# A change to a kernel

A Trainium2 kernel in raw Bass. Each change is traced through the code before it is run; then its result is given, and at the end why.

## The kernel

This version passes the check below. Parts that the changes do not touch are left out, as marked.

~~~python
from contextlib import ExitStack
from itertools import accumulate
import concourse.bass as bass
from concourse import mybir
F32 = mybir.dt.float32
BF16 = mybir.dt.bfloat16
F32R = mybir.dt.float32r
ALU = mybir.AluOpType
ACT = mybir.ActivationFunctionType
AX_X = mybir.AxisListType.X
P = 128
BANK = 512
EPS = 1e-5
HEADS = 16
class Chain:
    def __init__(self, engine, sem, done=0):
        self.engine, self.sem, self.done = engine, sem, done
    def __call__(self, instruction):
        self.done = self.done + 1
        instruction.then_inc(self.sem, 1)
        self.engine.wait_ge(self.sem, self.done)
def attention_and_butterfly_ffn(nc, x, w_qkv, b_qk_columns, b_v, w_exp, b_exp, up_planes, up_bias_columns, down_planes,
                                w_con_t, b_con, down_bias, out):
    B, N, D = x.shape
    HD = D // HEADS
    KD = D // P
    TILES = B * N // P
    CT = BANK // P
    CHUNKS = TILES // CT
    HID = w_exp.shape[1]
    HT = HID // P
    STAGES = up_planes.shape[0]
    PAIRS = HID // 2
    QB = 2048
    SUPER = B * N * HEADS // QB
    QG = QB // BANK
    QT = QB // P
    KT = N // P
    PARTS = 2
    ROWS = 3 * HD
    VW = 32
    MAX_PARTS = 2
    HALF_N = N // 2
    HALF_P = P // 2
    UNITS = KT // 2
    EXPS = QG * KT
    PIECES = N // BANK
    TILES_ALL = SUPER * QT
    UNITS_ALL = SUPER * UNITS
    TURN_TILE = 2
    AHEAD = QT + 5
    COLUMNS = PIECES - 1
    PAIRS_OF_TILE = PIECES // 2
    PAIRED = QT + TURN_TILE
    WEIGHT_OPS = 36
    LOWEST = -3.4e38
    q_dram = nc.dram_tensor("q_parts", [PARTS, B * D, N], F32, kind="Internal").ap()
    k_dram = nc.dram_tensor("k_parts", [PARTS, B * D, N], F32, kind="Internal").ap()
    diff_dram = nc.dram_tensor("k_difference_parts", [PARTS, B * D, BANK], F32, kind="Internal").ap()
    v_dram = nc.dram_tensor("v_columns", [B * HEADS, P, KT, HD], F32, kind="Internal").ap()
    xnt_dram = nc.dram_tensor("xn_transposed", [P, KD, B * N], F32, kind="Internal").ap()
    x_tiles = x.rearrange("b (t p) d -> p (b t) d", p=P)
    out_tiles = out.rearrange("b (t p) d -> p (b t) d", p=P)
    with ExitStack() as ctx:
        before_ffn = ctx.enter_context(ExitStack())
        def sb(name, shape, dt=F32, until=ctx):
            return until.enter_context(nc.sbuf_tensor(name, shape, dt))
        def sem(name):
            return ctx.enter_context(nc.semaphore(name))
        psum = ctx.enter_context(nc.psum_tensor("psum", [P, 8, BANK], F32))
        y = sb("y", [P, TILES, D])
        ident = sb("ident", [P, P])
        ident_bf = sb("ident_bf", [P, P], BF16)
        one = sb("one", [1, 2])
        warm = sb("warm", [1, 2])
        w_up = sb("w_up", [P, 3, HID])
        w_down_t = sb("w_down_t", [P, KD, HID])
        planes = sb("planes", [P, 2, 4, PAIRS], until=before_ffn)
        fold = sb("fold", [P, 3, PAIRS], until=before_ffn)
        q_rows = [sb("q_rows0", [P, QB], F32R, until=before_ffn)]
        k_rows = [sb("k_rows0", [P, HALF_N], F32R, until=before_ffn)]
        k_diff = [sb("k_diff0", [P, BANK], F32R, until=before_ffn)]
        prepare = ctx.enter_context(ExitStack())
        def row(vector, n=P):
            return vector.rearrange("(a d) -> a d", a=1).to_broadcast([n, vector.shape[0]])
        wqkv = sb("wqkv", [P, KD, 3 * D], until=prepare)
        bqk = sb("bqk", [P, 2 * KD], until=prepare)
        bv = sb("bv", [P, D], until=prepare)
        btail = sb("btail", [P, 2, D], until=prepare)
        stats = sb("stats", [P, 2 * CT, 6], until=prepare)
        mv = sb("mv", [P, 2 * CT, 2], until=prepare)
        std = sb("std", [P, 2, CT], until=prepare)
        rstd = sb("rstd", [P, 2, CT], until=prepare)
        eps = sb("eps", [P, 1], until=prepare)
        wait_slot = sb("wait_slot", [P, 1], until=prepare)
        xn = sb("xn", [P, 2 * CT, D], until=prepare)
        xnt = sb("xnt", [P, 2 * KD, BANK], until=prepare)
        v_sb = sb("v_sb", [P, 2 * HEADS, CT * HD], until=prepare)
        parts = sb("parts", [P, 2 * KD * PARTS, BANK], F32R, until=prepare)
        k_kept = sb("k_kept", [P, KD, BANK], until=prepare)
        diff_parts = sb("diff_parts", [P, KD * PARTS, BANK], F32R, until=prepare)
        s_q = [sem(f"q_rows_loaded{n}") for n in range(4)]
        s_k = [sem(f"k_rows_loaded{n}") for n in range(2)]
        LOADS, K_LOADS = 4, 6
        def load_q(sp, head, half, slot):
            rows = bass.ds(HD * head, HD)
            for lower in (0, HALF_P):
                for first, part, copies in ((0, 0, 2), (2, 1, 1)):
# ... lines 109 to 111 left out
        def load_k(sp, head, slot):
# ... lines 113 to 118 left out
            for first, count in ((0, 2), (2, 1)):
                lower = HALF_P + HD * first
                sp.dma_start(k_diff[slot][lower:lower + HD * count, :].bitcast(F32), diff_dram[0:count, rows, :])\
                  .then_inc(s_k[slot], 16)
        ps_xt, ps_qk, ps_v = psum[:, 0:2, :], psum[:, 2:6, :], psum[:, 6:8, :]
        s_w = sem("weights_loaded")
        s_ident = sem("ident_made")
        s_x = [sem(f"x_loaded{n}") for n in range(2)]
        s_moments = sem("moments_done")
        s_std = sem("std_done")
        s_rstd = sem("rstd_done")
        s_xn = sem("xn_done")
        s_res = sem("residual_bias_added")
        s_xt_ps = sem("xt_transposed")
        s_xt = sem("xt_copied")
        s_qk_ps = sem("qk_multiplied")
        s_high = sem("high_part_done")
        s_parts = sem("parts_done")
        s_kept = sem("k_kept")
        s_diff = sem("k_difference_done")
        s_diff_high = sem("k_difference_high_part")
        s_diff_low = sem("k_difference_split")
        s_diff_out = sem("k_difference_stored")
        s_v_ps = sem("v_multiplied")
        s_v = sem("v_done")
        s_parts_out = [sem(f"parts_stored{n}") for n in range(2 * KD)]
        s_v_out = [sem(f"v_stored{n}") for n in range(2)]
        s_xt_out = [sem(f"xt_stored{n}") for n in range(2)]
        def from_chunk(m):
            return ps_qk[:, m, :].rearrange("p (k t) -> p k t", t=QT) if m < KD else ps_qk[:, m, :]
        def in_chunk_order(m, dst):
            return dst.rearrange("p (t k) -> p k t", t=QT) if m < KD else dst
        def chunk_loop(step):
            for c in range(CHUNKS):
                step(c, c // 2, c % 2, min(c, 2), CHUNKS - c)
        IN_ROW = CHUNKS // B
        DIFF_FROM, DIFF_TO = IN_ROW - 2, IN_ROW - 1
        with nc.Block() as block:
            @block.gpsimd
            def _(pool):
                nc.gpsimd.memset(ident[:, :], 0.0).then_inc(s_ident, 1)
                nc.gpsimd.memset(ident_bf[:, :], 0.0).then_inc(s_ident, 1)
                nc.gpsimd.memset(one[:, :], 1.0).then_inc(s_ident, 1)
                nc.gpsimd.memset(eps[:, :], EPS).then_inc(s_ident, 1)
                pool.wait_ge(s_ident, 4)
                for m in (ident, ident_bf):
                    nc.gpsimd.affine_select(out=m[:, :], in_=m[:, :], compare_op=ALU.not_equal, fill=1.0,
                                            base=0, pattern=[[-1, P]], channel_multiplier=1).then_inc(s_ident, 1)
                pool.wait_ge(s_ident, 6)
                pool.wait_ge(s_w, 16 * 5)
                nc.gpsimd.tensor_tensor(btail[:, 0, :], btail[:, 0, :], btail[:, 1, :], ALU.add).then_inc(s_res, 1)
                pool.wait_ge(s_res, 1)
                tail_bias = btail[:, 0, :].unsqueeze(1).to_broadcast([P, CT, D])
                with pool.Fori(0, CHUNKS) as c:
                    pool.wait_ge(s_xn, CT * c + CT)
                    tiles = y[:, bass.ds(CT * c, CT), :]
                    nc.gpsimd.tensor_tensor(tiles, tiles, tail_bias, ALU.add).then_inc(s_res, 1)
            @block.sync
            def _(sp):
                sp.dma_start(y[:, 0:CT, :], x_tiles[:, 0:CT, :]).then_inc(s_x[0], 16)
                sp.dma_start(y[:, CT:2 * CT, :], x_tiles[:, CT:2 * CT, :]).then_inc(s_x[1], 16)
                sp.dma_start(wqkv[:, :, :], w_qkv.rearrange("(k p) n -> p k n", p=P)).then_inc(s_w, 16)
                sp.dma_start(bqk[:, :], b_qk_columns).then_inc(s_w, 16)
                sp.dma_start(bv[:, :], row(b_v)).then_inc(s_w, 16)
                sp.dma_start(btail[:, 0, :], row(b_con)).then_inc(s_w, 16)
                sp.dma_start(btail[:, 1, :], row(down_bias)).then_inc(s_w, 16)
                for c in range(2, 4):
                    sp.wait_ge(s_moments, 2 * CT * (c - 1))
                    sp.dma_start(y[:, CT * c:CT * c + CT, :], x_tiles[:, CT * c:CT * c + CT, :]).then_inc(s_x[c % 2], 16)
                def step(c, i, p, before, left):
                    if left == 4:
                        for m in range(2 * KD):
                            sp.wait_ge(s_parts_out[m], 16 * (CHUNKS // B))
                        sp.wait_ge(s_diff_out, 16 * KD)
                        load_k(sp, 0, 0)
                        load_q(sp, 0, 0, 0)
                    if left > 4:
                        sp.wait_ge(s_moments, 2 * CT * (c + 3))
                        sp.dma_start(y[:, bass.ds(CT * c + 4 * CT, CT), :],
                                     x_tiles[:, bass.ds(CT * c + 4 * CT, CT), :]).then_inc(s_x[p], 16)
                    b, of_row = c // (CHUNKS // B), c % (CHUNKS // B)
                    sp.wait_ge(s_xt, KD * c + KD)
                    sp.dma_start(xnt_dram[:, :, bass.ds(BANK * c, BANK)], xnt[:, KD * p:KD * p + KD, :]).then_inc(s_xt_out[p], 16)
                    for m in range(2 * KD):
                        sp.wait_ge(s_parts, 2 * KD * c + m + 1)
                        rows = bass.ds(D * b + P * (m % KD), P)
                        dst = (q_dram if m < KD else k_dram)[:, rows, bass.ds(BANK * of_row, BANK)]
                        sp.dma_start(dst.rearrange("n r k -> r n k"), parts[:, PARTS * m:PARTS * m + PARTS, :].bitcast(F32))\
                          .then_inc(s_parts_out[m], 16)
                    if of_row == DIFF_TO:
                        for k in range(KD):
                            sp.wait_ge(s_diff_low, KD * b + k + 1)
                            rows = bass.ds(D * b + P * k, P)
                            sp.dma_start(diff_dram[:, rows, :].rearrange("n r k -> r n k"),
                                         diff_parts[:, PARTS * k:PARTS * k + PARTS, :].bitcast(F32)).then_inc(s_diff_out, 16)
                    sp.wait_ge(s_v, 2 * c + 2)
                    dst = v_dram[bass.ds(HEADS * b, HEADS), :, bass.ds(CT * of_row, CT), :].rearrange("h p t d -> p h (t d)")
                    sp.dma_start(dst, v_sb[:, HEADS * p:HEADS * p + HEADS, :]).then_inc(s_v_out[p], 16)
                chunk_loop(step)
            @block.scalar
            def _(act):
                def deviation(c, p):
                    act.wait_ge(s_moments, 2 * CT * c + 2 * CT)
                    nc.scalar.activation(std[:, p, :], mv[:, CT * p:CT * p + CT, 1], ACT.Sqrt, bias=eps[:, :]).then_inc(s_std, 1)
                act.wait_ge(s_ident, 6)
                nc.scalar.activation(warm[0:1, 0:1], one[0:1, 0:1], ACT.Sqrt)
                deviation(0, 0)
                deviation(1, 1)
                act.wait_ge(s_xt_ps, 1)
                for k in range(KD):
                    nc.scalar.copy(xnt[:, k, :], ps_xt[:, k, :]).then_inc(s_xt, 1)
                act.wait_ge(s_w, 16 * 5)
                def step(c, i, p, before, left):
                    def copy_next(q):
                        act.wait_ge(s_xt_ps, c + 2)
                        if before:
                            act.wait_ge(s_xt_out[q], 16 * (i + p))
                            act.wait_ge(s_v_ps, 2 * c)
                        for k in range(KD):
                            nc.scalar.copy(xnt[:, KD * q + k, :], ps_xt[:, k, :]).then_inc(s_xt, 1)
                    for m in range(2 * KD):
                        if m == KD and left > 1:
                            copy_next(1 - p)
                        act.wait_ge(s_qk_ps, 2 * KD * c + m + 1)
                        if before:
                            act.wait_ge(s_parts_out[m], 16 * c)
                        nc.scalar.activation(in_chunk_order(m, parts[:, PARTS * m, :]), from_chunk(m),
                                             ACT.Identity, bias=bqk[:, m:m + 1]).then_inc(s_high, 1)
                    if left > 2:
                        deviation(c + 2, p)
                    b, of_row = c // IN_ROW, c % IN_ROW
                    if of_row == DIFF_TO:
                        for k in range(KD):
                            act.wait_ge(s_diff, KD * b + k + 1)
                            if b > 0:
                                act.wait_ge(s_diff_out, 16 * KD * b)
                            nc.scalar.copy(diff_parts[:, PARTS * k, :], k_kept[:, k, :]).then_inc(s_diff_high, 1)
                chunk_loop(step)
            @block.vector
            def _(dve):
                def x_tile(c, t):
                    return y[:, bass.ds(CT * c + t, 1), :].rearrange("p o d -> p (o d)")
                def moments(c, i, p, again=True):
                    dve.wait_ge(s_x[p], 16 * i + 16)
                    if again:
                        dve.wait_ge(s_xn, CT * c - CT)
                    for t in range(CT):
                        nc.vector.bn_stats(stats[:, CT * p + t, :], x_tile(c, t)).then_inc(s_moments, 1)
                    dve.wait_ge(s_moments, 2 * CT * c + CT)
                    nc.vector.memset(wait_slot[:, :], 0.0)
                    for t in range(CT):
                        nc.vector.bn_aggr(mv[:, CT * p + t, :], stats[:, CT * p + t, :]).then_inc(s_moments, 1)
                def normalise(c, p, again=True):
                    dve.wait_ge(s_std, c + 1)
                    if again:
                        dve.wait_ge(s_xt_ps, c - 1)
                    nc.vector.reciprocal(rstd[:, p, :], std[:, p, :]).then_inc(s_rstd, 1)
                    dve.wait_ge(s_rstd, c + 1)
                    for t in range(CT):
                        nc.vector.tensor_scalar(xn[:, CT * p + t, :], x_tile(c, t), mv[:, CT * p + t, 0:1],
                                                rstd[:, p, t:t + 1], ALU.subtract, ALU.mult).then_inc(s_xn, 1)
                for c in range(2):
                    moments(c, 0, c, again=False)
                    normalise(c, c, again=False)
                dve.wait_ge(s_w, 16 * 5)
                bv_pair = bv[:, :].unsqueeze(1).to_broadcast([P, 2, D]).rearrange("p t (h d) -> p t h d", d=HD)
                def low_part(c, m):
                    dve.wait_ge(s_high, 2 * KD * c + m + 1)
                    high = in_chunk_order(m, parts[:, PARTS * m, :].bitcast(F32))
                    nc.vector.scalar_tensor_tensor(in_chunk_order(m, parts[:, PARTS * m + 1, :]), from_chunk(m),
                                                   bqk[:, m:m + 1], high, ALU.add, ALU.subtract).then_inc(s_parts, 1)
                def step(c, i, p, before, left):
                    if left > 2:
                        moments(c + 2, i + 1, p)
                    for m in range(KD):
                        low_part(c, m)
                    if left > 2:
                        normalise(c + 2, p)
                    b, of_row = c // IN_ROW, c % IN_ROW
                    for m in range(KD, 2 * KD):
                        k = m - KD
                        if of_row == DIFF_FROM:
                            dve.wait_ge(s_high, 2 * KD * c + m + 1)
                            nc.vector.tensor_copy(k_kept[:, k, :], ps_qk[:, m, :]).then_inc(s_kept, 1)
                        if of_row == DIFF_TO:
                            dve.wait_ge(s_high, 2 * KD * c + m + 1)
                            dve.wait_ge(s_kept, KD * b + k + 1)
                            nc.vector.tensor_tensor(k_kept[:, k, :], k_kept[:, k, :], ps_qk[:, m, :], ALU.subtract).then_inc(s_diff, 1)
                        low_part(c, m)
                    if of_row == DIFF_TO:
                        for k in range(KD):
                            dve.wait_ge(s_diff_high, KD * b + k + 1)
                            nc.vector.tensor_tensor(diff_parts[:, PARTS * k + 1, :], k_kept[:, k, :],
                                                    diff_parts[:, PARTS * k, :].bitcast(F32), ALU.subtract).then_inc(s_diff_low, 1)
                    if before > 1:
                        dve.wait_ge(s_v_out[p], 16 * i)
                    for t in range(2):
                        dve.wait_ge(s_v_ps, 2 * c + t + 1)
                        dst = v_sb[:, HEADS * p:HEADS * p + HEADS, 2 * HD * t:2 * HD * t + 2 * HD]
                        nc.vector.tensor_tensor(dst.rearrange("p h (t d) -> p t h d", d=HD),
                                                ps_v[:, t, :].rearrange("p (t h d) -> p t h d", t=2, d=HD), bv_pair, ALU.add)\
                          .then_inc(s_v, 1)
                chunk_loop(step)
            @block.tensor
            def _(pe):
                def transposes(c, p, first=False):
                    pe.wait_ge(s_xn, CT * c + CT)
                    if not first:
                        pe.wait_ge(s_xt, KD * c)
                    for k in range(KD):
                        for t in range(CT):
                            last = nc.tensor.transpose(ps_xt[:, k, P * t:P * t + P],
                                                       xn[:, CT * p + t, P * k:P * k + P], ident[:, :])
                    last.then_inc(s_xt_ps, 1)
                pe.wait_ge(s_ident, 6)
                transposes(0, 0, first=True)
                pe.wait_ge(s_w, 16 * 5)
                def step(c, i, p, before, left):
                    pe.wait_ge(s_xt, KD * c + KD)
                    if before:
                        pe.wait_ge(s_parts, 2 * KD * c)
                    for m in range(2 * KD):
                        if m == KD and left > 1:
                            transposes(c + 1, 1 - p)
                        for k in range(KD):
                            last = nc.tensor.matmul(ps_qk[:, m, :], wqkv[:, k, P * m:P * m + P],
                                                    xnt[:, KD * p + k, :], start=(k == 0), stop=(k == KD - 1))
                        last.then_inc(s_qk_ps, 1)
                    if before:
                        pe.wait_ge(s_v, 2 * c)
                    for t in range(CT):
                        for k in range(KD):
                            last = nc.tensor.matmul(ps_v[:, t // 2, (t % 2) * D:(t % 2) * D + D],
                                                    xnt[:, KD * p + k, P * t:P * t + P],
                                                    wqkv[:, k, 2 * D:3 * D], start=(k == 0), stop=(k == KD - 1))
                        if t % 2:
                            last.then_inc(s_v_ps, 1)
                chunk_loop(step)
        prepare.close()
        probs = sb("probs", [P, 4, QG * BANK], until=before_ffn)
        v_cols = sb("v_cols", [P, 2 * KT, VW], until=before_ffn)
        q_rows += [sb(f"q_rows{n}", [P, QB], F32R, until=before_ffn) for n in range(1, 4)]
        k_rows += [sb("k_rows1", [P, HALF_N], F32R, until=before_ffn)]
        k_diff += [sb("k_diff1", [P, BANK], F32R, until=before_ffn)]
        o_t = sb("o_t", [P, QT, VW], until=before_ffn)
        maxima = sb("maxima", [P, 2, QT * COLUMNS], until=before_ffn)
        neg_max = sb("neg_max", [P, QT], until=before_ffn)
        neg_parts = sb("neg_parts", [P, MAX_PARTS * QT], BF16, until=before_ffn)
        neg_rows = sb("neg_rows", [MAX_PARTS * QT, P], F32R, until=before_ffn)
        recip = sb("recip", [P, QT], until=before_ffn)
        spill = sb("spill", [P, 2, BANK], until=before_ffn)
        merged = sb("merged", [P, BANK], BF16, until=before_ffn)
        ps_s = psum[:, 0:4, :]
        ps_max = psum[:, 4:7, :]
        ps_o = psum[:, 7, :]
        PIECE = [(1, 0), (1, 1), (0, 0), (1, 2), (0, 1), (0, 2), (1, 3), (0, 3)]
        DIFFERENCE, MERGED = 3, 6
        SCORE = [(r // 2 % 2, 2 * (r // 4) + r % 2) for r in range(2 * QG)]
        LAST_OF_HALF = [max(r for r in range(2 * QG) if SCORE[r][0] == h) for h in range(2)]
# ... lines 378 to 386 left out
        PAIR = [(1, 0), (0, 0), (1, 1), (0, 1)]
# ... lines 388 to 402 left out
        def region(n):
            return psum[:, bank_of[n], :]
        def spilled(n):
            return PAIRS_OF_TILE * PAIRED + n - PAIRED + 1
# ... lines 407 to 427 left out
        FIN = 3
        def wait_for_stores(engine):
            for m in range(2 * KD):
                engine.wait_ge(s_parts_out[m], 16 * CHUNKS)
            for p in range(2):
                engine.wait_ge(s_v_out[p], 16 * CHUNKS // 2)
                engine.wait_ge(s_xt_out[p], 16 * CHUNKS // 2)
        with nc.Block() as block:
            @block.gpsimd
            def _(pool):
# ... lines 438 to 451 left out
                def load_planes(n):
                    _, _, src, s = turns[n]
                    flat = src[s].rearrange("a b k -> (a b k)")
                    pool.dma_start(planes[:, n % 2, :, :].rearrange("p a k -> p (a k)"), row(flat)).then_inc(s_plane[n % 2], 16)
                def fold_weights(k):
                    n, r = rows_of_turns[k // 6]
# ... lines 458 to 461 left out
                    def plane(to, of):
                        index = 2 * of + to if down else 2 * to + of
                        return planes[:, n % 2, index, :].rearrange("p (n s) -> p n s", s=stride)
                    def tmp(q):
                        return fold[:, q, :].rearrange("p (n s) -> p n s", s=stride)
                    if k % 6 == 0:
                        if r == 0:
# ... lines 469 to 472 left out
                            pool.wait_ge(s_plane[n % 2], 16 * (n // 2 + 1))
                        nc.gpsimd.tensor_tensor(tmp(0), a, plane(0, 0), mult).then_inc(s_fold, 1)
                        chain.done += 1
                    if k % 6 == 1:
                        nc.gpsimd.tensor_tensor(tmp(1), b, plane(0, 1), mult).then_inc(s_fold, 1)
                        chain.done += 1
                    if k % 6 == 2:
# ... lines 480 to 499 left out
            def _(sp):
                def load_v(n, slot):
                    src = v_dram[bass.ds(n, 1), :, :, :].rearrange("o p t d -> (o p) t d")
                    sp.dma_start(v_cols[:, KT * slot:KT * slot + KT, 0:HD], src).then_inc(s_vc[slot], 16)
                def place_neg(m):
                    sp.wait_ge(s_region_free, vector_uses[use_of["neg", m]])
                    for lower in (0, HALF_P):
                        dst = q_rows[m % 4][lower + ROWS:lower + ROWS + MAX_PARTS, :].bitcast(F32)
                        sp.dma_start(dst, neg_rows[:, :].bitcast(F32)).then_inc(s_neg_in, 16)
                wait_for_stores(sp)
                load_q(sp, 0, 1, 1)
                sp.wait_ge(s_ones, 1)
                for slot in range(2):
                    for lower in (0, HALF_P):
                        dst = k_rows[slot][lower + ROWS:lower + ROWS + MAX_PARTS, :].bitcast(F32)
                        sp.dma_start(dst, probs[0:MAX_PARTS, 0, :]).then_inc(s_ones_in, 16)
                sp.wait_ge(s_set, 2)
                load_v(0, 0)
                place_neg(0)
                for s in range(SUPER):
                    head, more = s // 2 + 1, s + 2 < SUPER
                    if s > 0:
                        sp.wait_ge(s_exp, EXPS * s)
                    if more:
                        load_q(sp, head, s % 2, (s + 2) % 4)
                    if more and s % 2 == 0:
                        load_k(sp, head, head % 2)
                        if s > 0:
                            sp.wait_ge(s_pv, KT * s)
                        load_v(head, head % 2)
                    if s + 1 < SUPER:
                        place_neg(s + 1)
                sp.wait_ge(s_neg_in, 2 * 16 * SUPER)
                sp.wait_ge(s_ones_in, 16 * 4)
                for n in range(4):
                    sp.wait_ge(s_q[n], 16 * LOADS * SUPER // 4)
                for n in range(2):
                    sp.wait_ge(s_k[n], 16 * K_LOADS * SUPER // 4)
                    sp.wait_ge(s_vc[n], 16 * SUPER // 4)
            @block.scalar
            def _(act):
                def exp(u, r):
                    half, g = SCORE[r]
                    if g == 0 and u >= 2:
                        act.wait_ge(s_pv, 2 * (u - 2) + half + 1)
                    act.wait_ge(s_score, 2 * QG * u + r + 1)
                    nc.scalar.activation(probs[:, 2 * (u % 2) + half, BANK * g:BANK * g + BANK],
                                         ps_s[:, r % 4, :], ACT.Exp).then_inc(s_exp, 1)
                def minus_k():
                    wait_for_stores(act)
                    act.wait_ge(s_k[0], 16 * K_LOADS)
                    for lower in (0, HALF_P):
                        src, dst = (k[lower:lower + ROWS, :].rearrange("p (c two k) -> p c two k", two=2, k=BANK)[:, :, 1, :]
                                    for k in k_rows)
                        nc.scalar.activation(dst, src, ACT.Copy, scale=-1.0).then_inc(s_minus, 1)
                def rectify_pair(n, i):
                    nth = PAIRS_OF_TILE * n + i
                    act.wait_ge(s_diff_ps, nth + 1)
                    if nth >= QG:
                        act.wait_ge(s_region_free, vector_uses[use_of[(nth - QG) // PAIRS_OF_TILE, "second",
                                                                      (nth - QG) % PAIRS_OF_TILE]])
                    nc.scalar.activation(probs[:, 3, BANK * (nth % QG):BANK * (nth % QG) + BANK],
                                         region(use_of[n, "apart", i]), ACT.Relu).then_inc(s_spilled, 1)
                def rectify(n):
                    act.wait_ge(s_diff_ps, spilled(n))
                    if n >= PAIRED + 2:
                        act.wait_ge(s_region_free, vector_uses[use_of[n - 2, MERGED]])
                    nc.scalar.activation(spill[:, n % 2, :], region(use_of[n, DIFFERENCE]), ACT.Relu).then_inc(s_spilled, 1)
                minus_k()
                for n in range(PAIRED):
                    for i in range(PAIRS_OF_TILE):
                        rectify_pair(n, i)
                for n in range(PAIRED, AHEAD):
                    rectify(n)
                act.wait_ge(s_ones_in, 16 * 4)
                for r in range(QG):
                    exp(0, r)
                rectify(AHEAD)
                for r in range(QG, 2 * QG):
                    exp(0, r)
                for u in range(UNITS_ALL):
                    if u + 1 < UNITS_ALL:
                        for r in range(QG):
                            exp(u + 1, r)
                    if u + AHEAD + 1 < TILES_ALL:
                        rectify(u + AHEAD + 1)
                    if u + 1 < UNITS_ALL:
                        for r in range(QG, 2 * QG):
                            exp(u + 1, r)
            @block.vector
            def _(dve):
# ... lines 591 to 611 left out
                def negate(m):
                    dve.wait_ge(s_region_free, vector_uses[use_of[(QT - 1, "second", PAIRS_OF_TILE - 1) if m == 0 else
                                                                  (QT * m + QT - 1, PIECES - 1)]])
                    nc.vector.tensor_reduce(neg_max[:, :], maxima[:, m % 2, :].rearrange("p (t r) -> p t r", t=QT),
                                            axis=AX_X, op=ALU.max, negate=True).then_inc(s_fin, 1)
                def high_part(m):
                    dve.wait_ge(s_fin, FIN * m + 1)
                    nc.vector.tensor_copy(neg_parts[:, 0:QT], neg_max[:, :]).then_inc(s_fin, 1)
                def low_part(m):
                    dve.wait_ge(s_fin, FIN * m + 2)
                    nc.vector.tensor_tensor(neg_parts[:, QT:2 * QT], neg_max[:, :], neg_parts[:, 0:QT],
                                            ALU.subtract).then_inc(s_fin, 1)
                def copy_rows(m):
                    use = use_of["neg", m]
# ... lines 626 to 630 left out
                def turn(s):
                    dve.wait_ge(s_pv, KT * s + KT)
                    if s > 0:
                        dve.wait_ge(s_evac, s)
                    nc.vector.transpose(o_t[:, :, :].rearrange("p t v -> p (t v)"), ps_o).then_inc(s_o_free, 1)
                def invert(s):
                    dve.wait_ge(s_o_free, s + 1)
                    nc.vector.reciprocal(recip[:, :], o_t[:, :, HD]).then_inc(s_recip, 1)
# ... lines 639 to 663 left out
            def _(pe):
                def free_region(use):
                    before = use_before[use]
                    if before is not None and by_vector[before]:
                        pe.wait_ge(s_region_free, vector_uses[before])
                    if before is not None and by_scalar[before]:
                        pe.wait_ge(s_spilled, scalar_uses[before])
                def pairs(n, i):
                    m, t = divmod(n, QT)
                    if t == 0 and i == 0:
                        pe.wait_ge(s_q[m], 16 * LOADS)
                    for what, keys, second in (("apart", k_rows[0], 0), ("apart", k_rows[1], 1), ("second", k_rows[0], 1)):
                        for pair in (i, i + 1):
# ... lines 677 to 683 left out
                            if what == "second":
                                last.then_inc(s_region, 1)
                            elif keys is k_rows[1]:
                                last.then_inc(s_diff_ps, 1)
                def piece(n, j):
                    if j == DIFFERENCE:
# ... lines 690 to 703 left out
                def neg_to_rows(m):
                    use = use_of["neg", m]
                    pe.wait_ge(s_fin, FIN * (m + 1))
                    free_region(use)
                    turned = region(use)[0:MAX_PARTS * QT, 0:P // 2].bitcast(BF16)
                    nc.tensor.transpose(turned, neg_parts[:, :], ident_bf[:, :]).then_inc(s_region, 1)
                def score(u, r):
                    if u >= UNITS_ALL:
# ... lines 712 to 719 left out
                    nc.tensor.matmul(ps_s[:, r % 4, :], k_rows[s // 2 % 2][lower:lower + ROWS + MAX_PARTS, key:key + P],
                                     q_rows[s % 4][lower:lower + ROWS + MAX_PARTS, BANK * g:BANK * g + BANK],
                                     start=True, stop=True).then_inc(s_score, 1)
                def sums(u, half):
                    s, at = divmod(u, UNITS)
# ... lines 725 to 730 left out
                    for g in range(QG):
                        last = nc.tensor.matmul(ps_o[VW * g:VW * g + VW, :], v_cols[:, KT * (head % 2) + UNITS * half + at, :],
                                                probs[:, 2 * (u % 2) + half, BANK * g:BANK * g + BANK],
                                                start=(at == 0 and half == 0), stop=(at == UNITS - 1 and half == 1))
                    last.then_inc(s_pv, 1)
                pe.wait_ge(s_k[0], 16 * K_LOADS)
                pe.wait_ge(s_minus, 2)
# ... lines 738 to 809 left out
        def ffn_loop(engine, step):
            for p in range(2):
                step(p, 0, p, p == 0)
            with engine.Fori(1, CHUNKS // 2) as i:
                for p in range(2):
                    step(2 * i + p, i, p, False)
        with nc.Block() as block:
            @block.sync
            def _(sp):
                sp.dma_start(bias_up[:, 0, :], up_bias_columns).then_inc(s_bup, 16)
                def load(c, p):
                    sp.dma_start(xnt2[:, KD * p:KD * p + KD, :], xnt_dram[:, :, bass.ds(BANK * c, BANK)]).then_inc(s_xnt2[p], 16)
                load(0, 0)
                load(1, 1)
                def step(c, p, more=True):
                    if more:
                        sp.wait_ge(s_xp, c + 1)
                        load(c + 2, p)
                    sp.wait_ge(s_d, c + 1)
                    tiles = bass.ds(CT * c, CT)
                    sp.dma_start(out_tiles[:, tiles, :], y[:, tiles, :]).then_inc(s_out, 16)
                with sp.Fori(0, CHUNKS // 2 - 1) as i:
                    for p in range(2):
                        step(2 * i + p, p)
                for p in range(2):
                    step(CHUNKS - 2 + p, p, more=False)
                sp.wait_ge(s_out, 16 * CHUNKS)
                for p in range(2):
                    sp.wait_ge(s_xnt2[p], 16 * CHUNKS // 2)
            @block.tensor
            def _(pe):
                for m in range(HT):
                    if m == 4:
                        for n in range(HT):
                            last = nc.tensor.matmul(ps_d[:, 0, n:n + 1], w_up[0:1, 2, P * n:P * n + P], one[0:1, 0:1],
                                                    start=True, stop=True)
                        last.then_inc(s_bias_ps, 1)
                    if m >= 4:
                        pe.wait_ge(s_wt, m - 3)
                    for k in range(KD):
                        last = nc.tensor.transpose(ps_h[:, m % 4, P * k:P * k + P],
                                                   w_down_t[:, k, P * m:P * m + P], ident[:, :])
                    last.then_inc(s_wt_ps, 1)
                pe.wait_ge(s_wt, HT)
                pe.wait_ge(s_wu, KD)
                pe.wait_ge(s_bias, 1)
                def up(c, i, p, first):
                    pe.wait_ge(s_xp, c + 1)
                    for m in range(HT):
                        if m >= 4:
                            pe.wait_ge(s_h, HT * c + m - 3)
                        elif not first:
                            pe.wait_ge(s_h, HT * c)
                        passes = [(w, x, k) for k in range(KD)
                                  for w, x in ((w_up_high, xn_high), (w_up_low, xn_high), (w_up_high, xn_low))]
                        for n, (w, x, k) in enumerate(passes):
                            last = nc.tensor.matmul(ps_h[:, m % 4, :], w[:, k, P * m:P * m + P], x[:, KD * p + k, :],
                                                    start=(n == 0), stop=(n == len(passes) - 1))
                        last.then_inc(s_h_ps, 1)
                def down(c, p, first):
                    if not first:
                        pe.wait_ge(s_d, c)
                    for m in range(HT):
                        pe.wait_ge(s_h_low, HT * c + m + 1)
                        for t in range(CT):
                            for n, (h, w) in enumerate(((hidden_high, w_down_high), (hidden_low, w_down_high),
                                                        (hidden_high, w_down_low))):
                                last = nc.tensor.matmul(ps_d[:, t, 0:D], h[:, m, P * t:P * t + P], w[:, m, :],
                                                        start=(m == 0 and n == 0), stop=(m == HT - 1 and n == 2))
                    last.then_inc(s_d_ps, 1)
                def step(c, i, p, first):
                    up(c, i, p, first)
                    down(c, p, first)
                ffn_loop(pe, step)
            @block.scalar
            def _(act):
                for k in range(KD):
                    nc.scalar.copy(w_up_high[:, k, :], w_up[:, k, :]).then_inc(s_wu_high, 1)
                nc.scalar.activation(warm[0:1, 1:2], one[0:1, 0:1], ACT.Gelu)
                act.wait_ge(s_bias, 1)
                def step(c, i, p, first):
                    for m in range(HT):
                        act.wait_ge(s_h_ps, HT * c + m + 1)
                        if not first or m >= 2:
                            act.wait_ge(s_h_low, HT * c + m - 1)
                        nc.scalar.activation(gelus[:, m % 2, :], ps_h[:, m % 4, :], ACT.Gelu,
                                             bias=bias_up[:, 1, m:m + 1]).then_inc(s_h, 1)
                        act.wait_ge(s_h, HT * c + m + 1)
                        nc.scalar.copy(hidden_high[:, m, :], gelus[:, m % 2, :]).then_inc(s_h_high, 1)
                ffn_loop(act, step)
            @block.vector
            def _(dve):
                def split_xn(c, i, p):
                    slot = slice(KD * p, KD * p + KD)
                    dve.wait_ge(s_xnt2[p], 16 * (i + 1))
                    nc.vector.tensor_copy(xn_high[:, slot, :], xnt2[:, slot, :]).then_inc(s_xp_high, 1)
                    dve.wait_ge(s_xp_high, c + 1)
                    nc.vector.tensor_tensor(xn_low[:, slot, :], xnt2[:, slot, :], xn_high[:, slot, :].bitcast(F32),
                                            ALU.subtract).then_inc(s_xp, 1)
                def w_down_high_part(m):
                    dve.wait_ge(s_wt_ps, m + 1)
                    nc.vector.tensor_copy(w_down_high[:, m, :], ps_h[:, m % 4, 0:D]).then_inc(s_wt_high, 1)
                w_down_high_part(0)
                for m in range(HT):
                    if m % 4 < 3:
                        w_down_high_part(m + 1)
                    dve.wait_ge(s_wt_high, m + 1)
                    nc.vector.tensor_tensor(w_down_low[:, m, :], ps_h[:, m % 4, 0:D], w_down_high[:, m, :].bitcast(F32),
                                            ALU.subtract).then_inc(s_wt, 1)
                    if m == 3:
                        w_down_high_part(4)
                for k in range(KD):
                    dve.wait_ge(s_wu_high, k + 1)
                    nc.vector.tensor_tensor(w_up_low[:, k, :], w_up[:, k, :], w_up_high[:, k, :].bitcast(F32),
                                            ALU.subtract).then_inc(s_wu, 1)
                split_xn(0, 0, 0)
                dve.wait_ge(s_bup, 16)
                dve.wait_ge(s_bias_ps, 1)
                nc.vector.tensor_tensor(bias_up[:, 1, :], bias_up[:, 0, :], ps_d[:, 0, 0:HT], ALU.add).then_inc(s_bias, 1)
                def step(c, i, p, left):
                    for m in range(HT):
                        dve.wait_ge(s_h_high, HT * c + m + 1)
                        nc.vector.tensor_tensor(hidden_low[:, m, :], gelus[:, m % 2, :], hidden_high[:, m, :].bitcast(F32),
                                                ALU.subtract).then_inc(s_h_low, 1)
                    if left > 1:
                        split_xn(c + 1, i + p, 1 - p)
                    dve.wait_ge(s_d_ps, c + 1)
                    tiles = y[:, bass.ds(CT * c, CT), :]
                    nc.vector.tensor_tensor(tiles, ps_d[:, :, 0:D], tiles, ALU.add).then_inc(s_d, 1)
                with dve.Fori(0, CHUNKS // 2 - 1) as i:
                    for p in range(2):
                        step(2 * i + p, i, p, 2)
                for p in range(2):
                    step(CHUNKS - 2 + p, CHUNKS // 2 - 1, p, 2 - p)
def kernel(L0_attn_x, L0_attn_W_qkv, L0_attn_b_qkv, L0_ffn_W_exp, L0_ffn_b_exp, L0_ffn_up_weights, L0_ffn_up_bias,
# ... lines 945 to 947 left out
    from concourse.bass_utils import run_bass_kernel_spmd
    def planes(weights):
        return np.ascontiguousarray(np.asarray(weights).transpose(0, 2, 3, 1))
    def columns(vector):
        return np.asarray(vector).reshape(-1, P).T
    D = L0_attn_x.shape[-1]
# ... lines 954 to 964 left out
    for name, a in data.items():
        a = np.ascontiguousarray(a)
        arrays[f"in_{name}"] = a
        args.append(nc.dram_tensor(f"in_{name}", a.shape, mybir.dt.from_np(a.dtype), kind="ExternalInput").ap())
    shape = data["x"].shape
    out = nc.dram_tensor("out", shape, F32, kind="ExternalOutput").ap()
# ... lines 971 to 974 left out
~~~

## The check

Each version is built for the chip and then run in the instruction-level simulator with its race detector on. The run must end, and the outputs must be finite and agree with the reference within bounds. A version can fail by a data race, a semaphore race, a deadlock, NaN or inf, wrong values, a read of memory that it has not written, or a refusal by the build. The simulator fills memory that was never written with NaN and refuses most reads of bytes that still belong to an earlier tile.

## Change 1, to the kernel above

~~~diff
--- before.py
+++ after.py
@@ -75,15 +75,17 @@
         warm = sb("warm", [1, 2])
         w_up = sb("w_up", [P, 3, HID])
         w_down_t = sb("w_down_t", [P, KD, HID])
-        planes = sb("planes", [P, 2, 4, PAIRS], until=before_ffn)
-        fold = sb("fold", [P, 3, PAIRS], until=before_ffn)
         q_rows = [sb("q_rows0", [P, QB], F32R, until=before_ffn)]
         k_rows = [sb("k_rows0", [P, HALF_N], F32R, until=before_ffn)]
         k_diff = [sb("k_diff0", [P, BANK], F32R, until=before_ffn)]
         prepare = ctx.enter_context(ExitStack())
         def row(vector, n=P):
             return vector.rearrange("(a d) -> a d", a=1).to_broadcast([n, vector.shape[0]])
-        wqkv = sb("wqkv", [P, KD, 3 * D], until=prepare)
+        wqkv_high = sb("wqkv_high", [P, KD, 3 * D], F32R, until=prepare)
+        wqkv_low = sb("wqkv_low", [P, KD, 3 * D], F32R, until=prepare)
+        xt_high = sb("xt_high", [P, 2 * KD, BANK], F32R, until=prepare)
+        xt_low = sb("xt_low", [P, 2 * KD, BANK], F32R, until=prepare)
+        nbias = sb("nbias", [P, 2, CT], until=prepare)
         bqk = sb("bqk", [P, 2 * KD], until=prepare)
         bv = sb("bv", [P, D], until=prepare)
         btail = sb("btail", [P, 2, D], until=prepare)
@@ -96,6 +98,7 @@
         xn = sb("xn", [P, 2 * CT, D], until=prepare)
         xnt = sb("xnt", [P, 2 * KD, BANK], until=prepare)
         v_sb = sb("v_sb", [P, 2 * HEADS, CT * HD], until=prepare)
+        wqkv = v_sb[:, :, :].rearrange("p h c -> p (h c)")[:, 0:KD * 3 * D].rearrange("p (k n) -> p k n", k=KD)
         parts = sb("parts", [P, 2 * KD * PARTS, BANK], F32R, until=prepare)
         k_kept = sb("k_kept", [P, KD, BANK], until=prepare)
         diff_parts = sb("diff_parts", [P, KD * PARTS, BANK], F32R, until=prepare)
@@ -127,6 +130,11 @@
         s_moments = sem("moments_done")
         s_std = sem("std_done")
         s_rstd = sem("rstd_done")
+        s_nbias = sem("minus_mean_scaled")
+        s_wq_high = sem("w_qkv_high_parts")
+        s_wq = sem("w_qkv_split")
+        s_xt_high = sem("xt_high_parts")
+        s_xt_low = sem("xt_split")
         s_xn = sem("xn_done")
         s_res = sem("residual_bias_added")
         s_xt_ps = sem("xt_transposed")
@@ -177,7 +185,7 @@
             def _(sp):
                 sp.dma_start(y[:, 0:CT, :], x_tiles[:, 0:CT, :]).then_inc(s_x[0], 16)
                 sp.dma_start(y[:, CT:2 * CT, :], x_tiles[:, CT:2 * CT, :]).then_inc(s_x[1], 16)
-                sp.dma_start(wqkv[:, :, :], w_qkv.rearrange("(k p) n -> p k n", p=P)).then_inc(s_w, 16)
+                sp.dma_start(wqkv, w_qkv.rearrange("(k p) n -> p k n", p=P)).then_inc(s_w, 16)
                 sp.dma_start(bqk[:, :], b_qk_columns).then_inc(s_w, 16)
                 sp.dma_start(bv[:, :], row(b_v)).then_inc(s_w, 16)
                 sp.dma_start(btail[:, 0, :], row(b_con)).then_inc(s_w, 16)
@@ -220,25 +228,38 @@
                 def deviation(c, p):
                     act.wait_ge(s_moments, 2 * CT * c + 2 * CT)
                     nc.scalar.activation(std[:, p, :], mv[:, CT * p:CT * p + CT, 1], ACT.Sqrt, bias=eps[:, :]).then_inc(s_std, 1)
+                def x_tile(c, t):
+                    return y[:, bass.ds(CT * c + t, 1), :].rearrange("p o d -> p (o d)")
+                def normalise(c, p):
+                    act.wait_ge(s_nbias, c + 1)
+                    if c > 1:
+                        act.wait_ge(s_xt_ps, c - 1)
+                    for t in range(CT):
+                        nc.scalar.activation(xn[:, CT * p + t, :], x_tile(c, t), ACT.Identity, bias=nbias[:, p, t:t + 1],
+                                             scale=rstd[:, p, t:t + 1]).then_inc(s_xn, 1)
+                def copy_turned(c, q):
+                    act.wait_ge(s_xt_ps, c + 1)
+                    if c > 1:
+                        act.wait_ge(s_v_ps, 2 * (c - 1))
+                    for k in range(KD):
+                        nc.scalar.copy(xt_high[:, KD * q + k, :], ps_xt[:, k, :]).then_inc(s_xt_high, 1)
+                    if c > 1:
+                        act.wait_ge(s_xt_out[q], 16 * (c // 2))
+                    for k in range(KD):
+                        nc.scalar.copy(xnt[:, KD * q + k, :], ps_xt[:, k, :]).then_inc(s_xt, 1)
                 act.wait_ge(s_ident, 6)
                 nc.scalar.activation(warm[0:1, 0:1], one[0:1, 0:1], ACT.Sqrt)
-                deviation(0, 0)
-                deviation(1, 1)
-                act.wait_ge(s_xt_ps, 1)
+                for c in range(2):
+                    deviation(c, c)
+                    normalise(c, c)
+                act.wait_ge(s_w, 16 * 5)
                 for k in range(KD):
-                    nc.scalar.copy(xnt[:, k, :], ps_xt[:, k, :]).then_inc(s_xt, 1)
-                act.wait_ge(s_w, 16 * 5)
+                    nc.scalar.copy(wqkv_high[:, k, :], wqkv[:, k, :]).then_inc(s_wq_high, 1)
+                copy_turned(0, 0)
                 def step(c, i, p, before, left):
-                    def copy_next(q):
-                        act.wait_ge(s_xt_ps, c + 2)
-                        if before:
-                            act.wait_ge(s_xt_out[q], 16 * (i + p))
-                            act.wait_ge(s_v_ps, 2 * c)
-                        for k in range(KD):
-                            nc.scalar.copy(xnt[:, KD * q + k, :], ps_xt[:, k, :]).then_inc(s_xt, 1)
                     for m in range(2 * KD):
                         if m == KD and left > 1:
-                            copy_next(1 - p)
+                            copy_turned(c + 1, 1 - p)
                         act.wait_ge(s_qk_ps, 2 * KD * c + m + 1)
                         if before:
                             act.wait_ge(s_parts_out[m], 16 * c)
@@ -246,6 +267,7 @@
                                              ACT.Identity, bias=bqk[:, m:m + 1]).then_inc(s_high, 1)
                     if left > 2:
                         deviation(c + 2, p)
+                        normalise(c + 2, p)
                     b, of_row = c // IN_ROW, c % IN_ROW
                     if of_row == DIFF_TO:
                         for k in range(KD):
@@ -268,19 +290,30 @@
                     nc.vector.memset(wait_slot[:, :], 0.0)
                     for t in range(CT):
                         nc.vector.bn_aggr(mv[:, CT * p + t, :], stats[:, CT * p + t, :]).then_inc(s_moments, 1)
-                def normalise(c, p, again=True):
+                def scale_mean(c, p):
                     dve.wait_ge(s_std, c + 1)
-                    if again:
-                        dve.wait_ge(s_xt_ps, c - 1)
+                    if c > 1:
+                        dve.wait_ge(s_xn, CT * (c - 1))
                     nc.vector.reciprocal(rstd[:, p, :], std[:, p, :]).then_inc(s_rstd, 1)
                     dve.wait_ge(s_rstd, c + 1)
-                    for t in range(CT):
-                        nc.vector.tensor_scalar(xn[:, CT * p + t, :], x_tile(c, t), mv[:, CT * p + t, 0:1],
-                                                rstd[:, p, t:t + 1], ALU.subtract, ALU.mult).then_inc(s_xn, 1)
+                    nc.vector.scalar_tensor_tensor(nbias[:, p, :], mv[:, CT * p:CT * p + CT, 0], -1.0, rstd[:, p, :],
+                                                   ALU.mult, ALU.mult).then_inc(s_nbias, 1)
+                def low_turned(c, q):
+                    if c > 1:
+                        dve.wait_ge(s_v_ps, 2 * (c - 1))
+                    for k in range(KD):
+                        dve.wait_ge(s_xt_high, KD * c + k + 1)
+                        nc.vector.tensor_tensor(xt_low[:, KD * q + k, :], ps_xt[:, k, :], xt_high[:, KD * q + k, :].bitcast(F32),
+                                                ALU.subtract).then_inc(s_xt_low, 1)
                 for c in range(2):
                     moments(c, 0, c, again=False)
-                    normalise(c, c, again=False)
+                    scale_mean(c, c)
                 dve.wait_ge(s_w, 16 * 5)
+                for k in range(KD):
+                    dve.wait_ge(s_wq_high, k + 1)
+                    nc.vector.tensor_tensor(wqkv_low[:, k, :], wqkv[:, k, :], wqkv_high[:, k, :].bitcast(F32), ALU.subtract)\
+                      .then_inc(s_wq, 1)
+                low_turned(0, 0)
                 bv_pair = bv[:, :].unsqueeze(1).to_broadcast([P, 2, D]).rearrange("p t (h d) -> p t h d", d=HD)
                 def low_part(c, m):
                     dve.wait_ge(s_high, 2 * KD * c + m + 1)
@@ -293,7 +326,9 @@
                     for m in range(KD):
                         low_part(c, m)
                     if left > 2:
-                        normalise(c + 2, p)
+                        scale_mean(c + 2, p)
+                    if left > 1:
+                        low_turned(c + 1, 1 - p)
                     b, of_row = c // IN_ROW, c % IN_ROW
                     for m in range(KD, 2 * KD):
                         k = m - KD
@@ -312,6 +347,8 @@
                                                     diff_parts[:, PARTS * k, :].bitcast(F32), ALU.subtract).then_inc(s_diff_low, 1)
                     if before > 1:
                         dve.wait_ge(s_v_out[p], 16 * i)
+                    if before == 0:
+                        dve.wait_ge(s_wq, KD)
                     for t in range(2):
                         dve.wait_ge(s_v_ps, 2 * c + t + 1)
                         dst = v_sb[:, HEADS * p:HEADS * p + HEADS, 2 * HD * t:2 * HD * t + 2 * HD]
@@ -325,6 +362,7 @@
                     pe.wait_ge(s_xn, CT * c + CT)
                     if not first:
                         pe.wait_ge(s_xt, KD * c)
+                        pe.wait_ge(s_xt_low, KD * c)
                     for k in range(KD):
                         for t in range(CT):
                             last = nc.tensor.transpose(ps_xt[:, k, P * t:P * t + P],
@@ -332,30 +370,34 @@
                     last.then_inc(s_xt_ps, 1)
                 pe.wait_ge(s_ident, 6)
                 transposes(0, 0, first=True)
-                pe.wait_ge(s_w, 16 * 5)
+                pe.wait_ge(s_wq, KD)
                 def step(c, i, p, before, left):
-                    pe.wait_ge(s_xt, KD * c + KD)
+                    pe.wait_ge(s_xt_low, KD * c + KD)
                     if before:
                         pe.wait_ge(s_parts, 2 * KD * c)
+                    passes = [(w, x, k) for k in range(KD)
+                              for w, x in ((wqkv_high, xt_high), (wqkv_low, xt_high), (wqkv_high, xt_low))]
                     for m in range(2 * KD):
                         if m == KD and left > 1:
                             transposes(c + 1, 1 - p)
-                        for k in range(KD):
-                            last = nc.tensor.matmul(ps_qk[:, m, :], wqkv[:, k, P * m:P * m + P],
-                                                    xnt[:, KD * p + k, :], start=(k == 0), stop=(k == KD - 1))
+                        for n, (w, x, k) in enumerate(passes):
+                            last = nc.tensor.matmul(ps_qk[:, m, :], w[:, k, P * m:P * m + P], x[:, KD * p + k, :],
+                                                    start=(n == 0), stop=(n == len(passes) - 1))
                         last.then_inc(s_qk_ps, 1)
                     if before:
                         pe.wait_ge(s_v, 2 * c)
                     for t in range(CT):
-                        for k in range(KD):
+                        for n, (w, x, k) in enumerate(passes):
                             last = nc.tensor.matmul(ps_v[:, t // 2, (t % 2) * D:(t % 2) * D + D],
-                                                    xnt[:, KD * p + k, P * t:P * t + P],
-                                                    wqkv[:, k, 2 * D:3 * D], start=(k == 0), stop=(k == KD - 1))
+                                                    x[:, KD * p + k, P * t:P * t + P],
+                                                    w[:, k, 2 * D:3 * D], start=(n == 0), stop=(n == len(passes) - 1))
                         if t % 2:
                             last.then_inc(s_v_ps, 1)
                 chunk_loop(step)
         prepare.close()
         probs = sb("probs", [P, 4, QG * BANK], until=before_ffn)
+        planes = sb("planes", [P, 2, 4, PAIRS], until=before_ffn)
+        fold = sb("fold", [P, 3, PAIRS], until=before_ffn)
         v_cols = sb("v_cols", [P, 2 * KT, VW], until=before_ffn)
         q_rows += [sb(f"q_rows{n}", [P, QB], F32R, until=before_ffn) for n in range(1, 4)]
         k_rows += [sb("k_rows1", [P, HALF_N], F32R, until=before_ffn)]
~~~

### Trace

1. The diff, hunk by hunk.
- Hunk 1: `planes` and `fold` leave the early allocations. New SBUF: `wqkv_high`, `wqkv_low`, `xt_high`, `xt_low` (F32R) and `nbias`.
- Hunk 2: `wqkv` becomes a view of the first `KD * 3 * D` elements per partition of `v_sb`.
- Hunk 3: semaphores `s_nbias`, `s_wq_high`, `s_wq`, `s_xt_high`, `s_xt_low`.
- Hunk 4: the weight DMA lands in that view, still on `s_w`.
- Hunk 5: ScalarE takes over `normalise`. `copy_turned` replaces `copy_next` and reads `ps_xt` twice, into `xt_high` and into `xnt`. ScalarE also writes `wqkv_high`.
- Hunk 6: `normalise(c + 2, p)` follows `deviation` in the ScalarE step.
- Hunk 7: VectorE gets `scale_mean`, `low_turned` (reads `ps_xt`, writes `xt_low`) and the `wqkv_low` split.
- Hunks 8 and 9: those calls inside the step, and `wait_ge(s_wq, KD)` before the first `v_sb` write.
- Hunks 10 and 11: TensorE waits on `s_xt_low` and `s_wq` and runs three passes per k. `planes` and `fold` are allocated after `prepare.close()`.

2. Shapes. `ps_xt` is banks 0 and 1 and `ps_qk` is banks 2 to 5, indexed by `m < 2 * KD`, so KD = 2, D = 256, HD = 16, CT = 4. `ps_xt[:, k, :]` is all of bank k on all 128 partitions. Does the view fit? `v_sb` holds 32 × 64 = 2048 elements per partition and the view takes 1536, so it fits.

3. Space in the prepare phase. Added per partition: `wqkv_high` and `wqkv_low` 6 KiB each, `xt_high` and `xt_low` 8 KiB each, `nbias` 32 bytes. Removed: `wqkv` 6 KiB, and `planes` plus `fold`, 11 × PAIRS × 4 bytes. `w_down_high_part(m + 1)` under `m % 4 < 3` with `m == 4` cases implies HT = 8, HID = 1024, PAIRS = 512, so 22 KiB. That is 28 KiB out against 28 KiB and 32 bytes in. The attention phase holds the same tensors as before. Growth is negligible.

4. The alias of `wqkv` and `v_sb`. Writer: the DMA, counted on `s_w`. Readers: the ScalarE copy behind `act.wait_ge(s_w, 16 * 5)` and the VectorE subtract behind `dve.wait_ge(s_w, 16 * 5)` and `s_wq_high`. Can `v_sb` be overwritten early? At c = 0, `dve.wait_ge(s_wq, KD)` precedes the first write, and `s_wq` = 2 implies `s_wq_high` = 2. Both readers are finished by then. TensorE now reads only the high and low copies, behind `pe.wait_ge(s_wq, KD)`.

5. `normalise` on ScalarE. `nbias` and `rstd` of chunk c are read behind `s_nbias >= c + 1`, which follows `s_rstd >= c + 1`. Can `scale_mean(c)` overwrite slot p too soon? For c = 2 it waits `s_xn >= 4`, the end of chunk 0's normalise in the same slot. `xn` slot p is rewritten behind `s_xt_ps >= c - 1`; for c = 2 that is 1, chunk 0's transposes. GpSimd's write to `y` still waits `s_xn >= CT * c + CT`, now raised by the engine that reads `y` last. These orders hold.

6. `mv` reuse. `moments(c)` waits `s_xn >= CT * c - CT`, which follows `s_nbias` of chunk c − 2, so the read of `mv[..., 0]` is complete. `std` slot p is rewritten by `deviation(c + 2, p)` behind `s_moments`, downstream of the same chain. No gap here.

7. Deadlock, first trips. Prologue: VectorE `moments(0)` gives `s_moments` = 8, ScalarE `deviation(0)`, VectorE `scale_mean(0)`, ScalarE `normalise(0)`, then the same for chunk 1. Step 0: TensorE does m = 0, 1, then `transposes(1)` needs `s_xn >= 8`, `s_xt >= 2`, `s_xt_low >= 2`, all from the prologue. ScalarE at m = 2 runs `copy_turned(1, 1)` on `s_xt_ps >= 2`. VectorE after `low_part(0, 0..1)` reaches `scale_mean(2, 0)` and waits `s_std >= 3`. That comes from `deviation(2, 0)`, after ScalarE's m = 2, 3 activations, which need only `s_qk_ps` = 4; TensorE supplies it without VectorE. Then `low_turned(1, 1)` raises `s_xt_low` to 4, which TensorE's step 1 needs. At a middle trip c, `copy_turned(c + 1)` waits `s_v_ps >= 2c`, raised in TensorE's step c − 1. On the last trip `left` = 1 skips the transposes and both copies. No cycle forms.

8. `ps_xt` now has two reading engines. ScalarE's `copy_turned(0, 0)` issues, after `s_xt_ps >= 1`:
- `copy(xt_high[:, 0, :], ps_xt[:, 0, :])`, `s_xt_high` = 1
- `copy(xt_high[:, 1, :], ps_xt[:, 1, :])`, `s_xt_high` = 2
- `copy(xnt[:, 0, :], ps_xt[:, 0, :])`, `s_xt` = 1
- `copy(xnt[:, 1, :], ps_xt[:, 1, :])`, `s_xt` = 2

VectorE's `low_turned(0, 0)` waits only `s_xt_high >= KD * c + k + 1`: value 1 before reading bank 0, value 2 before reading bank 1. Does anything order VectorE's read of bank 0 against ScalarE's third copy, also of bank 0? `low_turned` has no wait on `s_xt`, and `copy_turned` has no wait on `s_xt_low`; for c = 0 it has no wait at all between its two loops. VectorE's earlier waits (`s_w`, `s_wq_high`) cover only instructions before `copy_turned`. So VectorE's read of bank 0 is free to run during the third copy, and its read of bank 1 during the fourth. The Trainium skill, page "PSUM — Partial Sum Buffer", states that two engines on one bank × quadrant at once raise `PSUM_COLLISION`, a ScalarE read against a VectorE read included, and that colliding readers mostly get wrong data. In the passing code ScalarE alone read `ps_xt`, and the shared reads of `ps_qk` are ordered by `dve.wait_ge(s_high, ...)`. The pair in the prologue is unordered, on all four quadrants of banks 0 and 1.

9. Later chunks. `low_turned(c + 1)` follows `scale_mean(c + 2)`, whose `s_std >= c + 3` comes from an activation behind `copy_turned(c + 1)` in ScalarE's queue; that gives at most an indirect order. At `left` = 2, `scale_mean` is skipped and that link is gone, so the last chunk's `low_turned` has the same gap as step 8.

10. TensorE's side. `transposes(c)` waits `s_xt >= KD * c` and `s_xt_low >= KD * c`, which covers both readers of the previous chunk. The matmuls wait `s_xt_low >= KD * c + KD`, implying `s_xt_high`. `xt_high` and `xt_low` slot q are rewritten behind `s_v_ps >= 2 * (c - 1)`, the end of chunk c − 2's matmuls. Each group sets `start` on n = 0 and closes before the next opens. The three-pass F32R pattern drops only low × low. F32R matmul operands come from ScalarE and VectorE writes, and no DMA casts.

11. `planes` and `fold` now sit on freed prepare bytes that the stores may still read. The lines that first load and order them are left out.

12. Weighing. Space, alias, normalise and the wait graph close on printed lines. The missing order in step 8 stands on every schedule, arises in the prologue, before step 11's question could matter, and returns at the last chunk. The forecast is a PSUM bank conflict between ScalarE's `xnt` copy and VectorE's `low_turned` read of `ps_xt`, reported as a data race.

Verdict before the run: it fails with a data race (chance of passing: 14 in 100).

### Result

The version failed with a data race.

~~~text
PsumBankConflict: PSUM bank conflict (core 0): DVE READ(psum) and the earlier Activation READ(psum) both use PSUM bank 0, partitions 0-31, and nothing orders them: the earlier instruction is Activation instruction #16 and engine DVE is only synchronized with Activation instructions through #14.
Prior Instruction I-362 : ACT TensorCopy out=[dt.float32@xnt_set:[[2048, 128], [1, 512]]] in=[dt.float32@psum_set:[[4096, 128], [1, 512]]]  update:S[xt_copied]++1
Current Instruction I-815 : DVE TensorTensor wait:S[xt_high_parts]>=1 out=[dt.float32r@xt_low_set:[[2048, 128], [1, 512]]] in=[dt.float32@psum_set:[[4096, 128], [1, 512]], dt.float32@xt_high_set:[[2048, 128], [1, 512]]] op=AluOpType.subtract  update:S[xt_split]++1
~~~

## Trying a fix

Step 8 found this fault: DVE's I-815 is `low_turned`'s bank 0 read, Activation's I-362 (#16) is the `xnt` copy, and `xt_high_parts` >= 1 reaches only #14. A wait on `s_xt` supplies the order for both banks and every chunk. Step 11's likely gap gets a guard.

~~~diff
--- before.py
+++ after.py
@@ -304,4 +304,5 @@
                     for k in range(KD):
                         dve.wait_ge(s_xt_high, KD * c + k + 1)
+                        dve.wait_ge(s_xt, KD * c + k + 1)
                         nc.vector.tensor_tensor(xt_low[:, KD * q + k, :], ps_xt[:, k, :], xt_high[:, KD * q + k, :].bitcast(F32),
                                                 ALU.subtract).then_inc(s_xt_low, 1)
@@ -493,4 +494,6 @@
                 mult, add = ALU.mult, ALU.add
                 def load_planes(n):
+                    if n == 0:
+                        wait_for_stores(pool)
                     _, _, src, s = turns[n]
                     flat = src[s].rearrange("a b k -> (a b k)")
~~~

Count `KD * c + k + 1` of `s_xt` is ScalarE's last read of bank k, so VectorE reads after both copies, also at the last chunk. The `xnt` copy waits on transposes, earlier matmuls and a store two chunks back, none needing this `low_turned`, so no cycle appears. The guard orders `planes` after the stores from freed bytes and repeats a wait if left-out lines hold one. Those lines and the build remain the risk. Chance of passing: 80 in 100.

The patched version passed the check.

The run confirms the wait on `s_xt`; the patched version was not run on a chip. That line cures the fault, and the kept `s_xt_high` wait is now redundant. Given up: for the first and the last chunk, VectorE's bank 0 read can no longer overlap ScalarE's bank 1 `xt_high` copy; for the chunks between, the `s_std` wait in `scale_mean` already kept the two apart. Pairing both copies per k in `copy_turned` would allow that overlap again. The `load_planes` guard guesses at left-out lines and is not proven needed, as no run tested it alone.

## Why change 1 failed

The deciding rule stands in the Trainium skill, page "PSUM — Partial Sum Buffer": two engines must not use one bank × quadrant at once, reads against reads included. A chip would be harmed too: by that page overlapping readers raise `PSUM_COLLISION` and mostly get wrong data. Before the change ScalarE alone read `ps_xt`, so no wait between the two engines was needed there.

The trace in hindsight. Step 8 decided it: it listed the four copies and found only the `s_xt_high` wait in `low_turned`.

Step 3 inferred HT = 8 and PAIRS = 512 from the `m == 4` cases, as these sizes are not printed; the run shows that the build accepted the space. Step 9's gap at the last chunk was not reached by the failing run; the patched version closes it with the same `s_xt` wait. Step 11 rested on left-out lines; the patched version passes with the moved `planes` and `fold`, but it also adds the guard, so its run does not settle whether those lines already ordered the loads.

To carry over. When a change lets a second engine read or write a PSUM bank, list both engines' accesses to it and check that every pair that shares a 32-partition quadrant is ordered, for example by a wait on either side. A wait raised by the first of several accesses does not cover the later ones. Two reads from different engines conflict as well.
